# A change to a kernel

A Trainium2 kernel in Tile for eight cores. Each change is traced through the code before it is run; then its result is given, and at the end why.

## The inputs

From the reference program:

~~~python
kernel_name = 'mk_adaln_d1_jaxref_r8_f9d887'
~~~

The reference program's inputs, by name, type and shape, before any split over the cores:

~~~text
L0_attn_x: bfloat16 [4, 1024, 256]
L0_attn_Wq: bfloat16 [256, 256]
L0_attn_Wk: bfloat16 [256, 64]
L0_attn_Wv: bfloat16 [256, 64]
L0_attn_Wout: bfloat16 [256, 256]
L0_ffn_gate_w: bfloat16 [64, 256]
L0_ffn_gate_bias: bfloat16 [64]
L0_ffn_w1: bfloat16 [64, 64, 256]
L0_ffn_w2: bfloat16 [64, 256, 64]
L0_ffn_shared_up: bfloat16 [256, 256]
L0_ffn_shared_down: bfloat16 [256, 256]
L0_c: bfloat16 [4, 256]
L0_wmod: bfloat16 [256, 1536]
~~~

## The kernel

This version passes the check below.

~~~python
import numpy as np
from contextlib import ExitStack
import concourse.bass as bass
import concourse.tile as tile
from concourse import mybir
from ml_dtypes import bfloat16 as npbf16
BF = mybir.dt.bfloat16
F32 = mybir.dt.float32
ACT = mybir.ActivationFunctionType
ALU = mybir.AluOpType
def input_shard_spec():
    return {
        "L0_attn_x": (("core_a", "core_b"), None, None),
        "L0_c": (("core_a", "core_b"), None),
    }
def _consts():
    ident = np.eye(128, dtype=np.float32)
    rot = np.zeros((128, 128), np.float32)
    sel = np.zeros((128, 128), np.float32)
    e16 = np.zeros((128, 128), np.float32)
    for kh in range(4):
        o = 32 * kh
        for d in range(8):
            rot[o + d + 8, o + d] = -1.0
            rot[o + d, o + d + 8] = 1.0
        sel[o + 16, kh] = 1.0
        e16[0, o + 16] = 1.0
    frac = np.arange(0, 16, 2, dtype=np.float32) / np.float32(16)
    ts = np.float32(10000.0) ** frac
    ang = np.arange(1024, dtype=np.float32)[:, None] * (np.float32(1.0) / ts)[None, :]
    cs = np.zeros((128, 2, 1024), np.float32)
    for kh in range(4):
        for d in range(16):
            cs[32 * kh + d, 0] = np.cos(ang[:, d % 8])
            cs[32 * kh + d, 1] = np.sin(ang[:, d % 8])
        cs[32 * kh + 16, 0] = 1.0
    cs2 = np.stack([cs, np.concatenate([cs[:, :, 512:], cs[:, :, :512]], axis=2)], axis=0)
    aug = np.arange(128) % 32 == 16
    onesk = np.ones((128, 128), np.float32)
    onesk[aug, :] = 0.0
    onesk[:, aug] = 0.0
    pack = np.concatenate([ident, rot, sel, e16, onesk], axis=1).astype(npbf16)
    epsc = np.zeros((128, 7), np.float32)
    epsc[:, 0] = 1e-5
    epsc[:, 1] = 1e-6
    epsc[:, 2] = np.where(aug, 1.0, 1e-6)
    epsc[:, 3] = np.where((np.arange(128) // 32) % 2 == 0, 0.0, -30000.0)
    epsc[:, 4] = np.where((np.arange(128) // 32) % 2 == 1, 0.0, -30000.0)
    epsc[:, 5] = (np.arange(128) // 32) % 2 == 0
    epsc[:, 6] = (np.arange(128) // 32) % 2 == 1
    ex = np.zeros((128, 32, 2, 64), np.float32)
    for e in range(64):
        ex[e, e % 32, e // 32, :] = 1.0
    return ident, pack, cs2.reshape(2 * 128, 2048).astype(npbf16), epsc, ex.reshape(128, 4096).astype(npbf16)
def kernel(tc, ins, outs):
    nc = tc.nc
    P = 128
    x, c_in = ins["L0_attn_x"], ins["L0_c"]
    out = outs[0]
    ident_np, pack_np, cs_np, eps_np, ex_np = _consts()
    ident32_d = nc.inline_tensor(ident_np, name="ident32")
    pack_d = nc.inline_tensor(pack_np, name="packc")
    cs_d = nc.inline_tensor(cs_np, name="cossin")
    eps_d = nc.inline_tensor(eps_np, name="epsc")
    ex_d = nc.inline_tensor(ex_np, name="expand")
    E = mybir.EngineType
    nc.scalar.preload_act_table_set("natural_log_exp_and_others")
    pid = nc.sync.partition_id()
    half = pid % 2
    with ExitStack() as es:
        cp = es.enter_context(tc.tile_pool(name="const", bufs=1))
        wk = es.enter_context(tc.tile_pool(name="work", bufs=2))
        pp = es.enter_context(tc.tile_pool(name="probs", bufs=4))
        dr = es.enter_context(tc.tile_pool(name="dram", bufs=2, space=bass.MemoryType.DRAM))
        psS = es.enter_context(tc.psum_pool(name="psS", bufs=2))
        psA = es.enter_context(tc.psum_pool(name="psA", bufs=1))
        psH = es.enter_context(tc.psum_pool(name="psH", bufs=1))
        psY = es.enter_context(tc.psum_pool(name="psY", bufs=1))
        psM = es.enter_context(tc.psum_pool(name="psM", bufs=1))
        bank = {"a": psA, "h": psH, "y": psY, "m": psM}
        def ps(tag, shape, dt, name):
            return bank[tag].tile(shape, dt, name=name, tag=tag)
        es.enter_context(tc.manual_schedule(engines={E.PE, E.Activation, E.DVE, E.Pool, E.SP}))
        mm = nc.tensor.matmul
        cT = cp.tile([P, 2], BF, name="cT")
        with nc.allow_non_contiguous_dma(reason="tiny"):
            nc.scalar.dma_start(out=cT[:], in_=c_in[0, :].rearrange("(k p) -> p k", p=P))
        wmod = cp.tile([P, 2, 1536], BF, name="wmod")
        wmv = ins["L0_wmod"].rearrange("(k p) m -> p k m", p=P)
        nc.scalar.dma_start(out=wmod[:, :, 0:512], in_=wmv[:, :, 0:512])
        eps = cp.tile([P, 7], F32, name="eps")
        nc.scalar.dma_start(out=eps[:], in_=eps_d[:, :])
        xt = cp.tile([P, 8, 256], BF, name="xt")
        nc.sync.dma_start(out=xt[:, 0:4, :], in_=x[0, bass.ds(half * 512, 512), :].rearrange("(t p) c -> p t c", p=P))
        nc.sync.dma_start(out=xt[:, 4:8, :], in_=x[0, bass.ds((1 - half) * 512, 512), :].rearrange("(t p) c -> p t c", p=P))
        pack = cp.tile([P, 640], BF, name="pack")
        nc.sync.dma_start(out=pack[:], in_=pack_d[:, :])
        ident, rot, sel, e16, onesk = (pack[:, 128 * i : 128 * i + 128] for i in range(5))
        wkv = cp.tile([P, 2, 2, 64], BF, name="wkv")
        nc.sync.dma_start(out=wkv[:, :, 0, :], in_=ins["L0_attn_Wk"].rearrange("(k p) m -> p k m", p=P))
        wqn = cp.tile([P, 2, 256], BF, name="wqn")
        nc.sync.dma_start(out=wqn[:], in_=ins["L0_attn_Wq"].rearrange("(k p) m -> p k m", p=P))
        cs = cp.tile([P, 2, 1024], BF, name="cs")
        nc.sync.dma_start(out=cs[:].rearrange("p a b -> p (a b)"), in_=cs_d[bass.ds(half * 128, 128), :])
        nc.sync.dma_start(out=wkv[:, :, 1, :], in_=ins["L0_attn_Wv"].rearrange("(k p) m -> p k m", p=P))
        nc.sync.dma_start(out=wmod[:, :, 512:1536], in_=wmv[:, :, 512:1536])
        wo = cp.tile([P, 4, 256], BF, name="wo")
        wo_v = ins["L0_attn_Wout"].rearrange("(kh g d) c -> kh d g c", kh=4, g=4)
        ones = cp.tile([P, 512], BF, name="ones")
        nc.vector.memset(ones[:], 1.0)
        wt_ = psS.tile([P, 2, 512], F32, name="warmup", tag="s")
        def warm(n, w=None):
            for _ in range(n):
                mm(wt_[:, 0, :] if w is None else w, lhsT=ones[:, 0:128], rhs=ones[:], start=True, stop=True)
        wkp = cp.tile([P, 2, 2, 4, 32], BF, name="wkp")
        nc.vector.memset(wkp[:], 0.0)
        wq = cp.tile([P, 2, 2, 4, 4, 32], BF, name="wq")
        nc.vector.memset(wq[:], 0.0)
        nc.vector.memset(wo[:], 0.0)
        va = cp.tile([P, 8, 4, 32], BF, name="va")
        nc.gpsimd.memset(va[:], 1.0)
        for kh in range(4):
            nc.sync.dma_start(out=wo[32 * kh : 32 * kh + 16, :, :], in_=wo_v[kh])
        w2d = [dr.tile([256, 1024], BF, name=f"w2d{q}", tag=f"w2d{q}", bufs=1) for q in range(4)]
        for q in range(4):
            nc.sync.dma_start(out=w2d[q][:, :].rearrange("h (e i) -> h e i", e=16), in_=ins["L0_ffn_w2"][16 * q : 16 * q + 16].rearrange("e h i -> h e i"))
        ident32 = cp.tile([P, 128], F32, name="ident32")
        nc.sync.dma_start(out=ident32[:], in_=ident32_d[:, :])
        bias = cp.tile([P, 64], BF, name="bias")
        nc.sync.dma_start(out=bias[:], in_=ins["L0_ffn_gate_bias"][:].partition_broadcast(P))
        w1T = cp.tile([P, 2, 34 * 128], BF, name="w1T")
        w2T = cp.tile([P, 34, 256], BF, name="w2T")
        gwT = cp.tile([P, 2, 64], BF, name="gwT")
        nc.sync.dma_start_transpose(out=gwT[:], in_=ins["L0_ffn_gate_w"][:, :])
        w1f = ins["L0_ffn_w1"].rearrange("e i h -> (e i) h")
        for q in range(4):
            nc.sync.dma_start_transpose(out=w1T[:, :, q * 1024 : (q + 1) * 1024], in_=w1f[q * 1024 : (q + 1) * 1024, :])
        nc.sync.dma_start_transpose(out=w1T[:, :, 4096:4352], in_=ins["L0_ffn_shared_up"][:, :])
        nc.sync.dma_start_transpose(out=w2T[:, 32:34, :], in_=ins["L0_ffn_shared_down"][:, :])
        for q in range(4):
            nc.sync.dma_start_transpose(out=w2T[:, 8 * q : 8 * q + 8, :], in_=w2d[q][:, :])
        ex = cp.tile([P, 32, 128], BF, name="ex")
        nc.sync.dma_start(out=ex[:].rearrange("p a b -> p (a b)"), in_=ex_d[:, :])
        wkv_k = wkv[:, :, 0, :].rearrange("p k (h d) -> p k h d", h=4)
        nc.gpsimd.tensor_copy(wkp[:, :, 0, :, 0:16], wkv_k)
        nc.gpsimd.tensor_copy(wkp[:, :, 1, :, 8:16], wkv_k[:, :, :, 0:8])
        nc.gpsimd.tensor_scalar(wkp[:, :, 1, :, 0:8], wkv_k[:, :, :, 8:16], -1.0, None, op0=ALU.mult)
        sce = cp.tile([P, 2], F32, name="sce")
        nc.scalar.activation(sce[:], cT[:], ACT.Exp, scale=-1.0)
        wqv = [wqn[:, k, :].rearrange("p (h g d) -> p g h d", h=4, g=4) for k in range(2)]
        for k in range(2):
            nc.scalar.copy(wq[:, k, 0, :, :, 0:16], wqv[k])
            nc.gpsimd.tensor_copy(wq[:, k, 1, :, :, 8:16], wqv[k][:, :, :, 0:8])
            nc.gpsimd.tensor_scalar(wq[:, k, 1, :, :, 0:8], wqv[k][:, :, :, 8:16], -1.0, None, op0=ALU.mult)
        sc = cp.tile([P, 2], BF, name="sc")
        modc = cp.tile([P, 8], F32, name="modc")
        gg = cp.tile([P, 2, 256], F32, name="gg")
        wog = cp.tile([P, 4, 256], BF, name="wog")
        def modcols(lo, cols, tag):
            mps = ps(tag, [P, 4], F32, "mps")
            for j, cb_ in enumerate(cols):
                for k in range(2):
                    mm(mps[:, j : j + 1], lhsT=wmod[:, k, cb_ * 128 : cb_ * 128 + 128], rhs=sc[:, k : k + 1], start=(k == 0), stop=(k == 1))
            return lambda: (
                nc.vector.tensor_copy(modc[:, lo : lo + 2], mps[:, 0:2]),
                nc.vector.tensor_scalar(modc[:, lo + 2 : lo + 4], mps[:, 2:4], 1.0, None, op0=ALU.add),
            )
        st = cp.tile([P, 8, 6], F32, name="st")
        mv = cp.tile([P, 8, 2], F32, name="mv")
        rs = cp.tile([P, 8], F32, name="rs")
        xn = wk.tile([P, 8, 256], BF, name="xn", tag="w2r", bufs=3)
        hT = cp.tile([P, 2, 1024], BF, name="hT")
        kTh = [cp.tile([P, 1024], BF, name=f"kT{i}") for i in range(2)]
        def k_fin(i, t1, ri, lo):
            nc.vector.tensor_tensor(kTh[i][:, lo : lo + 512], t1[:, 0, :], ri[:], op=ALU.mult)
        qT = cp.tile([P, 4, 4, 128], BF, name="qT")
        def bn(t):
            nc.vector.bn_stats(st[:, t, :], xt[:, t, :])
        def ag(t):
            nc.vector.bn_aggr(mv[:, t, :], st[:, t, :])
        def rstd(hf):
            s_ = slice(hf * 4, hf * 4 + 4)
            nc.scalar.activation(rs[:, s_], mv[:, s_, 1], ACT.Ln, bias=eps[:, 0:1])
            nc.scalar.activation(rs[:, s_], rs[:, s_], ACT.Exp, scale=-0.5)
        def xnorm(u, eng):
            eng.tensor_scalar(xn[:, u, :], xt[:, u, :], mv[:, u, 0:1], rs[:, u : u + 1], op0=ALU.subtract, op1=ALU.mult)
        def transposes(hf, k, tag):
            tp = ps(tag, [P, 512], BF, "tp")
            for t in range(4):
                nc.tensor.transpose(tp[:, t * 128 : t * 128 + 128], xn[:, hf * 4 + t, k * 128 : k * 128 + 128], ident)
            return tp
        def hT_dve(hf, k, tp):
            nc.vector.tensor_scalar(hT[:, k, hf * 512 : hf * 512 + 512], tp[:], modc[:, 2 + k : 3 + k], modc[:, k : k + 1], op0=ALU.mult, op1=ALU.add)
        def hT_act(hf, k, tp):
            nc.scalar.activation(hT[:, k, hf * 512 : hf * 512 + 512], tp[:], ACT.Identity, scale=modc[:, 2 + k : 3 + k], bias=modc[:, k : k + 1])
        def kproj(hf, rt, dst):
            if rt == 0:
                mm(dst, lhsT=e16, rhs=ones[:], start=True, stop=False)
            for k in range(2):
                mm(dst, lhsT=wkp[:, k, rt, :, :].rearrange("p h d -> p (h d)"), rhs=hT[:, k, hf * 512 : hf * 512 + 512], start=(k == 0 and rt == 1), stop=(k == 1))
        def vproj(hf, tag):
            vp = ps(tag, [P, 4, 64], F32, "vp")
            for t in range(4):
                for k in range(2):
                    mm(vp[:, t, :], lhsT=hT[:, k, hf * 512 + t * 128 : hf * 512 + t * 128 + 128], rhs=wkv[:, k, 1, :], start=(k == 0), stop=(k == 1))
            return vp
        def v_evac(hf, vp):
            nc.vector.tensor_copy(va[:, hf * 4 : hf * 4 + 4, :, 0:16], vp[:].rearrange("p t (h d) -> p t h d", h=4))
        def rope_mults(nm, plain, rotd, n, w, tok0, pool_t2):
            t1 = wk.tile([P, n, w], BF, name="t1" + nm, tag="t1")
            t2 = wk.tile([P, n, w], BF, name="t2" + nm, tag="t2")
            csb = [cs[:, i, tok0 : tok0 + w].unsqueeze(1).broadcast_to([P, n, w]) for i in range(2)]
            (nc.gpsimd if pool_t2 else nc.vector).tensor_tensor(t2[:], rotd.rearrange("p (n w) -> p n w", n=n), csb[1], op=ALU.mult)
            nc.vector.tensor_tensor(t1[:], plain.rearrange("p (n w) -> p n w", n=n), csb[0], op=ALU.mult)
            return t1, t2
        def rope_sum(t1, t2, eng=None):
            (eng or nc.vector).tensor_tensor(t1[:], t1[:], t2[:], op=ALU.add)
        def sumsq(sq, n, tag, w):
            ss = ps(tag, [P, w], F32, "ss")
            for g in range(n):
                mm(ss[:], lhsT=onesk, rhs=sq[:, g * w : g * w + w], start=(g == 0), stop=(g == n - 1))
            return ss
        def rinv_ln(ss, w, dim):
            ri = wk.tile([P, w], F32, name="ri", tag=f"ri{w}", bufs=1 if w == 512 else 2)
            nc.scalar.activation(ri[:], ss[:], ACT.Ln, scale=1.0 / dim, bias=eps[:, 2:3])
            return ri
        nn = cp.tile([P, 3, 512], BF, name="nn")
        nk2 = nn[:, 0:2, :].rearrange("p a t -> p (a t)")
        nq2 = nn[:, 2, :].rearrange("p (c t) -> p c t", c=4)
        def norm2(dst, ss, ri, eng=None):
            nc.vector.tensor_tensor(dst, ss[:], ri[:], op=ALU.mult)
            (eng or nc.gpsimd).tensor_tensor(dst, dst, ri[:], op=ALU.mult)
        def rinv_exp(ri, w, off=None):
            rib = wk.tile([P, w], BF, name="rib", tag=f"rib{w}", bufs=4 if w == 128 else 2)
            nc.scalar.activation(rib[:], ri[:], ACT.Exp, scale=-0.5, bias=0.0 if off is None else eps[:, 3 + off : 4 + off])
            return rib
        s_tiles, p_tiles, av_tiles = {}, {}, {}
        def S(n, s=None):
            if n >= 64:
                return
            c, kb, hp = n // 16, (n % 16) // 2, n % 2
            if s is None:
                s = psS.tile([P, 2, 512], F32, name="s", tag="s")
            for h2 in range(2):
                o = 64 * h2
                mm(s[:, h2, :], lhsT=kTh[hp][o : o + 64, kb * 128 : kb * 128 + 128], rhs=qT[o : o + 64, c, :, :].rearrange("p g t -> p (g t)"), start=True, stop=True)
            s_tiles[n] = s
        def EXP(n):
            hp = n % 2
            if hp == 0:
                p_tiles[n // 2] = pp.tile([P, 4, 512], BF, name="pt", tag="pt")
            pt = p_tiles[n // 2]
            nc.scalar.activation(pt[:, 2 * hp : 2 * hp + 2, :], s_tiles.pop(n)[:], ACT.Exp, scale=0.25)
        def AV(kk):
            c, kb = kk // 8, kk % 8
            if kb == 0:
                av_tiles[c] = ps("a", [P, 512], F32, "av")
            av, pt = av_tiles[c], p_tiles.pop(kk)
            for kh in range(4):
                mm(av[32 * kh : 32 * kh + 32, :], lhsT=va[:, kb, kh, :], rhs=pt[:, 2 * (kh % 2) + kh // 2, :], start=(kb == 0), stop=(kb == 7), tile_position=(0, 32 * kh))
        x1s, x2bs, st_ = {}, {}, {}
        def c_avs(c):
            avs = wk.tile([P, 4, 128], BF, name="avs", tag="avs")
            nc.vector.tensor_copy(avs[:].rearrange("p g t -> p (g t)"), av_tiles.pop(c)[:])
            st_["avs"] = avs
        def c_dn(c):
            avs = st_["avs"]
            dn = ps("m", [P, 4, 4], F32, "dn")
            for g in range(4):
                mm(dn[:, g, :], lhsT=avs[:, g, :], rhs=sel[:, 0:4], start=True, stop=True)
            rec = wk.tile([P, 4, 4], F32, name="rec", tag="rec")
            nc.vector.reciprocal(rec[:], dn[:])
            recb = wk.tile([P, 4, 4, 32], BF, name="recb", tag="recb")
            nc.vector.tensor_copy(recb[:], rec[:].unsqueeze(3).broadcast_to([P, 4, 4, 32]))
            st_["recb"] = recb
        def c_db(c):
            avs, recb = st_["avs"], st_["recb"]
            db = ps("m", [P, 4, 128], F32, "db")
            for g in range(4):
                mm(db[:, g, :], lhsT=recb[:, g, :, :].rearrange("p a b -> p (a b)"), rhs=ident, start=True, stop=True)
            enc = wk.tile([P, 4, 128], BF, name="enc", tag="enc")
            nc.vector.tensor_tensor(enc[:], avs[:], db[:], op=ALU.mult)
            st_["enc"] = enc
        def c_ap(c):
            enc = st_["enc"]
            ap = ps("m", [P, 256], F32, "ap")
            for g in range(4):
                mm(ap[:], lhsT=enc[:, g, :], rhs=wog[:, g, :], start=(g == 0), stop=(g == 3))
            x1 = wk.tile([P, 256], F32, name="x1", tag="x1", bufs=3)
            nc.vector.tensor_tensor(x1[:], ap[:], xt[:, c, :], op=ALU.add)
            x1s[c] = x1
            st2 = wk.tile([P, 6], F32, name="st2", tag="st2")
            mv2 = wk.tile([P, 2], F32, name="mv2", tag="mv2")
            nc.vector.bn_stats(st2[:], x1[:])
            nc.vector.bn_aggr(mv2[:], st2[:])
            st_["mv2"] = mv2
        def c_rs(c):
            r2s = wk.tile([P, 1], F32, name="r2s", tag="r2s")
            nc.scalar.activation(r2s[:], st_["mv2"][:, 1:2], ACT.Ln, bias=eps[:, 0:1])
            nc.scalar.activation(r2s[:], r2s[:], ACT.Exp, scale=-0.5)
            st_["r2s"] = r2s
        def c_x2(c):
            x2 = wk.tile([P, 256], F32, name="x2", tag="x2", bufs=1)
            nc.vector.tensor_scalar(x2[:], x1s[c][:], st_["mv2"][:, 0:1], st_["r2s"][:], op0=ALU.subtract, op1=ALU.mult)
            st_["x2"] = x2
        def c_tp2(c):
            x2 = st_["x2"]
            if c == 3:
                tps = [ps(t_, [P, 128], F32, "tp2") for t_ in "mh"]
                tps = [t_[:] for t_ in tps]
            else:
                tp = ps("m", [P, 2, 128], F32, "tp2")
                tps = [tp[:, k, :] for k in range(2)]
            for k in range(2):
                nc.tensor.transpose(tps[k], x2[:, k * 128 : k * 128 + 128], ident32[:])
            x2f = wk.tile([P, 2, 128], F32, name="x2f", tag="x2f", bufs=1)
            x2b = wk.tile([P, 2, 128], BF, name="x2b", tag="x2b")
            for k in range(2):
                if c == 3 and k == 1:
                    nc.scalar.activation(x2f[:, k, :], tps[k], ACT.Identity, scale=modc[:, 6 + k : 7 + k], bias=modc[:, 4 + k : 5 + k])
                else:
                    nc.vector.tensor_scalar(x2f[:, k, :], tps[k], modc[:, 6 + k : 7 + k], modc[:, 4 + k : 5 + k], op0=ALU.mult, op1=ALU.add)
            if c == 3:
                nc.vector.tensor_copy(x2b[:, 0, :], x2f[:, 0, :])
                nc.scalar.copy(x2b[:, 1, :], x2f[:, 1, :])
            else:
                nc.vector.tensor_copy(x2b[:], x2f[:])
            x2bs[c] = x2b
            st_["x2f"] = x2f
        gw32 = cp.tile([P, 2, 64], F32, name="gw32")
        def c_lg(c):
            x2f = st_["x2f"]
            lg = ps("m", [P, 64], F32, "lg")
            for k in range(2):
                mm(lg[:], lhsT=x2f[:, k, :], rhs=gw32[:, k, :], start=(k == 0), stop=(k == 1))
            st_["lg"] = lg
        def c_sg(c):
            scr = wk.tile([P, 64], F32, name="scr", tag="scr")
            nc.scalar.activation(scr[:], st_["lg"][:], ACT.Exp, scale=-1.0)
            st_["scr"] = scr
        def c_r1(c):
            scr = st_["scr"]
            nc.vector.tensor_scalar(scr[:], scr[:], 1.0, None, op0=ALU.add)
            nc.vector.reciprocal(scr[:], scr[:])
            sb = wk.tile([P, 64], F32, name="sb", tag="sb")
            nc.vector.tensor_tensor(sb[:], scr[:], bias[:], op=ALU.add)
            st_["sb"] = sb
        def c_r2(c):
            sb = st_["sb"]
            t8 = wk.tile([P, 8, 8], F32, name="t8", tag="t8")
            for g in range(8):
                nc.vector.max(t8[:, g, :], sb[:, g * 8 : g * 8 + 8])
            gs = wk.tile([P, 8], F32, name="gs", tag="gs")
            nc.vector.tensor_tensor(gs[:], t8[:, :, 0], t8[:, :, 1], op=ALU.add)
            gm = wk.tile([P, 8], F32, name="gm", tag="gm")
            nc.vector.max(gm[:], gs[:])
            msk = wk.tile([P, 8], F32, name="msk", tag="msk")
            nc.vector.tensor_scalar(msk[:], gs[:], gm[:, 3:4], -1e30, op0=ALU.is_lt, op1=ALU.mult)
            st_["msk"] = msk
        def c_r3(c):
            sb, msk, scr = st_["sb"], st_["msk"], st_["scr"]
            mk = wk.tile([P, 64], F32, name="mk", tag="mk")
            nc.vector.tensor_tensor(mk[:].rearrange("p (g e) -> p g e", g=8), sb[:].rearrange("p (g e) -> p g e", g=8), msk[:].unsqueeze(2).broadcast_to([P, 8, 8]), op=ALU.add)
            m8 = wk.tile([P, 8], F32, name="m8", tag="m8")
            nc.vector.max(m8[:], mk[:])
            wd = wk.tile([P, 2, 32], BF, name="wd", tag="wd")
            sm = wk.tile([P, 1], F32, name="sm", tag="sm", bufs=3)
            nc.vector.scalar_tensor_tensor(wd[:].rearrange("p t i -> p i t"), mk[:].rearrange("p (i t) -> p i t", t=2), m8[:, 5:6], scr[:].rearrange("p (i t) -> p i t", t=2), op0=ALU.is_ge, op1=ALU.mult, accum_out=sm[:])
            st_["wd"] = wd
            sms[c] = sm
        sms = {}
        def c_sm(c):
            sm = sms[c]
            nc.vector.tensor_scalar(sm[:], sm[:], 1e-20, 0.4, op0=ALU.add, op1=ALU.mult)
            nc.vector.reciprocal(sm[:], sm[:])
        wbs = {}
        wts_all = [cp.tile([P if c == 3 else 64, 128], BF, name=f"wts{c}") for c in range(4)]
        nc.gpsimd.memset(wts_all[3][:], 0.0)
        def c_wt(c):
            wtp = ps("m", [64, 128], BF, "wtp")
            nc.tensor.transpose(wtp[:], st_["wd"][:].rearrange("p t i -> p (t i)"), ident)
            wts = wts_all[c]
            if c in (1, 2):
                nc.scalar.copy(wts[0:64, :], wtp[:])
            else:
                nc.vector.tensor_copy(wts[0:64, :], wtp[:])
            st_["wts"] = wts
            wdr = dr.tile([64, 128], BF, name="wdr", tag="wdr")
            nc.sync.dma_start(out=wdr[:], in_=wts[0:64, :])
            wb = wk.tile([P, 32, 128], BF, name="wb", tag="sqb")
            for lo, hi in ((0, 16), (16, 32)) if c < 3 else ((24, 32),):
                for t in range(2):
                    nc.sync.dma_start(
                        out=wb[64 * t : 64 * t + 64, lo:hi, :].rearrange("p i k -> p (i k)"),
                        in_=wdr[32 * t + lo : 32 * t + hi, :].rearrange("i k -> (i k)").partition_broadcast(64),
                    )
            wbs[c] = wb
        sqs, ys = {}, {}
        GR = [8, 0, 1, 2, 3, 4, 5, 6, 7]
        def mm1(c, h, j, blk):
            for k in range(2):
                mm(h[:, j, :], lhsT=w1T[:, k, blk * 128 : blk * 128 + 128], rhs=x2bs[c][:, k, :], start=(k == 0), stop=(k == 1))
        def e_up(c, i, tail=False):
            b4 = GR[i]
            nb = 4 if b4 < 8 else 2
            if tail:
                h = psS.tile([P, 4, 128], F32, name="h", tag="s")
            else:
                h = ps("h" if i % 2 == 1 or i == 8 else "y" if c == 0 else "m", [P, 4, 128], F32, "h")
            for j in range(nb):
                mm1(c, h, j, b4 * 4 + j)
            sq = wk.tile([P, 4, 128], BF, name="sq", tag="sq", bufs=14)
            if tail:
                u = wk.tile([P, 4, 128], BF, name="u", tag="u", bufs=3)
                nc.scalar.activation(u[:, 0:nb, :], h[:, 0:nb, :], ACT.Relu)
                nc.scalar.activation(sq[:, 0:nb, :], u[:, 0:nb, :], ACT.Square)
            else:
                hs_[c, i] = h
                if not on_act(c, i):
                    e_relu(c, i, sq)
            sqs[c, i] = sq
        hs_ = {}
        def on_act(c, i):
            return i % 2 == 0 and i < 8
        def e_relu(c, i, sq=None):
            nb = 4 if GR[i] < 8 else 2
            h = hs_.pop((c, i))
            sq = sqs[c, i] if sq is None else sq
            u = wk.tile([P, 4, 128], BF, name="u", tag="u", bufs=3)
            if on_act(c, i):
                nc.scalar.activation(u[:, 0:nb, :], h[:, 0:nb, :], ACT.Relu)
            else:
                nc.vector.tensor_scalar(u[:, 0:nb, :], h[:, 0:nb, :], 0.0, None, op0=ALU.max)
            (nc.vector if i % 2 == 1 else nc.gpsimd).tensor_tensor(sq[:, 0:nb, :], u[:, 0:nb, :], u[:, 0:nb, :], op=ALU.mult)
        def e_w(c, i, eng=None):
            b4 = GR[i]
            if b4 < 8:
                sq = sqs[c, i]
                (eng or nc.vector).tensor_tensor(sq[:], sq[:], wbs[c][:, b4 * 4 : b4 * 4 + 4, :], op=ALU.mult)
        def e_mm2(y, r2, j, blk, first, last):
            mm(y, lhsT=r2[:, j, :], rhs=w2T[:, blk, :], start=first, stop=last)
        gg1 = gg[:, 1, :]
        def e_down(c, i):
            b4 = GR[i]
            if i == 0:
                ys[c] = ps("y", [P, 2, 256], F32, "y")
                for j in range(2):
                    e_mm2(ys[c][:, 1, :], sqs[c, i], j, b4 * 4 + j, j == 0, j == 1)
            else:
                for j in range(4):
                    e_mm2(ys[c][:, 0, :], sqs[c, i], j, b4 * 4 + j, i == 1 and j == 0, i == 8 and j == 3)
        def e_base(c):
            t = wk.tile([P, 256], F32, name="yb", tag="yb")
            nc.vector.tensor_tensor(t[:], ys[c][:, 1, :], gg1, op=ALU.mult)
            (nc.vector if c == 3 else nc.gpsimd).tensor_tensor(t[:], t[:], x1s[c][:], op=ALU.add)
            ys[c, "b"] = t
        oall = cp.tile([P, 4, 256], BF, name="oall")
        every = [cp.tile([P, 8, 256], BF, name=f"every{c}") for c in range(4)]
        hold = {}
        def open_cc():
            hold["cc"] = es.enter_context(tc.collective(replica_groups=[list(range(8))], shared_outs=[e[:] for e in every], sems=4))
        def e_send(c):
            cc = hold["cc"]
            hold[c] = cc.remote_dma_broadcast_einops(every[c][:], oall[:, c, :], remote_sem=cc.sems[c], repeat="R p f -> S p R f")
        def e_out(c):
            yo = wk.tile([P, 256], F32, name="yo", tag="yo", bufs=1)
            nc.vector.scalar_tensor_tensor(yo[:], ys[c][:, 0, :], sms[c][:], gg1, op0=ALU.mult, op1=ALU.mult)
            nc.vector.tensor_tensor(oall[:, c, :], yo[:], ys[c, "b"][:], op=ALU.add)
            e_send(c)
        def e_store(c):
            cc = hold["cc"]
            cc.wait_inc(cc.sems[c], hold[c], acquire=[every[c][:]])
            for b in range(2):
                (nc.sync if b == 0 or c < 3 else nc.scalar).dma_start(
                    out=out[2 * b : 2 * b + 2].rearrange("b (r t p) c -> t p (b r) c", p=P, r=2)[c],
                    in_=every[c][:, 4 * b : 4 * b + 4, :],
                )
        def q_proj(c, tag):
            qp = ps(tag, [P, 4, 128], F32, "qp")
            for g in range(4):
                for k in range(2):
                    mm(qp[:, g, :], lhsT=wq[:, k, 0, g, :, :].rearrange("p h d -> p (h d)"), rhs=hT[:, k, c * 128 : c * 128 + 128], start=(k == 0), stop=(k == 1))
            raw = wk.tile([P, 512], BF, name="raw", tag="raw", bufs=3)
            nc.vector.tensor_copy(raw[:], qp[:].rearrange("p g t -> p (g t)"))
            sq = wk.tile([P, 512], BF, name="sqq", tag="sqq")
            nc.vector.tensor_tensor(sq[:], raw[:], raw[:], op=ALU.mult)
            st_["q", c] = raw, sq
        def q_ss(c, tag):
            st_["qss", c] = sumsq(st_["q", c][1], 4, tag, 128)
        def q_ri(c):
            st_["qri", c] = rinv_exp(rinv_ln(st_["qss", c], 128, 256), 128)
        def q_cs(c):
            raw = st_["q", c][0][:].rearrange("p (g t) -> p g t", g=4)
            csr = wk.tile([P, 2, 128], BF, name="csr", tag="csr")
            nc.vector.tensor_tensor(csr[:], cs[:, :, c * 128 : c * 128 + 128], st_["qri", c][:].unsqueeze(1).broadcast_to([P, 2, 128]), op=ALU.mult)
            a = wk.tile([P, 4, 128], BF, name="qa", tag="t1")
            b = wk.tile([P, 4, 128], BF, name="qb", tag="t2")
            nc.vector.tensor_tensor(b[:], raw, csr[:, 1:2, :].broadcast_to([P, 4, 128]), op=ALU.mult)
            nc.gpsimd.tensor_tensor(a[:], raw, csr[:, 0:1, :].broadcast_to([P, 4, 128]), op=ALU.mult)
            st_["qab", c] = a, b
        def q_rot(c, tag):
            a, b = st_["qab", c]
            r = ps(tag, [P, 512], F32, "rq")
            mm(r[:], lhsT=rot, rhs=b[:].rearrange("p g t -> p (g t)"), start=True, stop=True)
            nc.vector.tensor_tensor(qT[:, c, :, :].rearrange("p g t -> p (g t)"), a[:].rearrange("p g t -> p (g t)"), r[:], op=ALU.add)
        for t in range(4):
            bn(t)
        nc.vector.tensor_scalar(sce[:], sce[:], 1.0, None, op0=ALU.add)
        for t in range(4):
            ag(t)
        nc.vector.reciprocal(sce[:], sce[:])
        nc.vector.tensor_tensor(sc[:], sce[:], cT[:], op=ALU.mult)
        rstd(0)
        warm(13)
        mod0 = modcols(0, [0, 1, 2, 3], "a")
        warm(4)
        bn(4)
        mod0()
        for u in range(4):
            xnorm(u, nc.vector)
        tp0 = transposes(0, 0, "h")
        tp1 = transposes(0, 1, "m")
        bn(5)
        hT_dve(0, 0, tp0)
        hT_act(0, 1, tp1)
        for t in (6, 7):
            bn(t)
        for t in range(4, 8):
            ag(t)
        rstd(1)
        warm(4)
        kp0 = psS.tile([P, 2, 512], F32, name="kp0", tag="s")
        kproj(0, 0, kp0[:, 0, :])
        sqk = wk.tile([P, 512], BF, name="sqk", tag="sqq")
        nc.scalar.activation(sqk[:], kp0[:, 0, :], ACT.Square)
        kr0 = ps("y", [P, 512], F32, "kr0")
        kproj(0, 1, kr0[:])
        qp0 = psS.tile([P, 2, 512], F32, name="qp0", tag="s")
        qr0 = ps("a", [P, 512], F32, "qr0")
        def qproj0(rt, dst):
            for g in range(4):
                for k in range(2):
                    mm(dst[:, g * 128 : g * 128 + 128], lhsT=wq[:, k, rt, g, :, :].rearrange("p h d -> p (h d)"), rhs=hT[:, k, 0:128], start=(k == 0), stop=(k == 1))
        qproj0(0, qp0[:, 0, :])
        ssk = sumsq(sqk, 1, "h", 512)
        sqq = wk.tile([P, 512], BF, name="sqq0", tag="sqq")
        nc.scalar.activation(sqq[:], qp0[:, 0, :], ACT.Square)
        k1, k2 = rope_mults("k", kp0[:, 0, :], kr0[:], 1, 512, 0, False)
        lnk = rinv_ln(ssk, 512, 64)
        qproj0(1, qr0[:])
        ssq = sumsq(sqq, 4, "m", 128)
        rope_sum(k1, k2, nc.gpsimd)
        rika = rinv_exp(lnk, 512, 0)
        lnq = rinv_ln(ssq, 128, 256)
        riq = rinv_exp(lnq, 128)
        rikb = rinv_exp(lnk, 512, 1)
        q1, q2 = rope_mults("q", qp0[:, 0, :], qr0[:], 4, 128, 0, False)
        rope_sum(q1, q2)
        k_fin(0, k1, rika, 0)
        nc.vector.tensor_tensor(qT[:, 0, :, :], q1[:], riq[:].unsqueeze(1).broadcast_to([P, 4, 128]), op=ALU.mult)
        k_fin(1, k1, rikb, 0)
        for u in range(4, 8):
            xnorm(u, nc.gpsimd if u % 2 == 0 else nc.vector)
        vp0 = vproj(0, "y")
        w2_ = ps("a", [P, 512], F32, "warm2")
        norm2(nq2[:, 0, :], ssq, riq)
        warm(5, w2_[:])
        S(0)
        S(1)
        tp2 = transposes(1, 0, "m")
        tp3 = transposes(1, 1, "a")
        v_evac(0, vp0)
        hT_dve(1, 0, tp2)
        hT_dve(1, 1, tp3)
        norm2(nk2[:, 0:512], ssk, rika)
        fill = {}
        post, mid = {}, {}
        def at(n, *fs):
            fill.setdefault(n, []).extend(fs)
        def late(n, *fs):
            post.setdefault(n, []).extend(fs)
        K1 = {}
        def k1_plain():
            K1["p"] = ps("y", [P, 512], F32, "kp1")
            kproj(1, 0, K1["p"][:])
            K1["sq"] = wk.tile([P, 512], BF, name="sqk1", tag="sqq")
        def k1_rot():
            K1["r"] = ps("m", [P, 512], F32, "kr1")
            kproj(1, 1, K1["r"][:])
        def k1_sq():
            nc.scalar.activation(K1["sq"][:], K1["p"][:], ACT.Square)
        def k1_mult():
            K1["t"] = rope_mults("k1", K1["p"][:], K1["r"][:], 1, 512, 512, False)
            rope_sum(*K1["t"], nc.gpsimd)
        def k1_ss():
            K1["ss"] = sumsq(K1["sq"], 1, "h", 512)
        def k1_ri():
            ln = rinv_ln(K1["ss"], 512, 64)
            K1["ri"] = rinv_exp(ln, 512)
            nc.vector.tensor_tensor(nk2[:, 512:1024], K1["ss"][:], K1["ri"][:], op=ALU.mult)
        def k1_norm():
            nc.gpsimd.tensor_tensor(nk2[:, 512:1024], nk2[:, 512:1024], K1["ri"][:], op=ALU.mult)
        def k1_fin():
            t = K1["t"][0][:, 0, :]
            nc.vector.tensor_tensor(t, t, K1["ri"][:], op=ALU.mult)
            for i in range(2):
                nc.vector.tensor_scalar(kTh[i][:, 512:1024], t, eps[:, 5 + i : 6 + i], None, op0=ALU.mult)
        def v1():
            v_evac(1, vproj(1, "y"))
        late(0, k1_plain)
        at(1, k1_rot)
        at(2, k1_sq, k1_mult)
        late(2, k1_ss)
        at(3, k1_ri)
        late(3, v1)
        at(4, k1_fin, k1_norm)
        G = {}
        def mod1():
            modcols(4, [6, 7, 8, 9], "h")()
        def mod0b():
            scb = cp.tile([P, 2, 128], BF, name="scb")
            nc.vector.tensor_copy(scb[:], sc[:].unsqueeze(2).broadcast_to([P, 2, 128]))
            G["scb"] = scb
        def mod2():
            gps = ps("h", [P, 512], F32, "gps")
            for j, base in enumerate((512, 1280)):
                for k in range(2):
                    mm(gps[:, j * 256 : j * 256 + 256], lhsT=G["scb"][:, k, :], rhs=wmod[:, k, base : base + 256], start=(k == 0), stop=(k == 1))
            nc.vector.tensor_copy(gab, gps[:])
        gab = gg[:].rearrange("p a b -> p (a b)")
        def mod3a():
            gsg = wk.tile([P, 512], F32, name="gsg", tag="ri512", bufs=1)
            nc.vector.tensor_scalar(gsg[:], gab, 0.0, 2.0, op0=ALU.is_ge, op1=ALU.mult)
            nc.vector.tensor_scalar(gsg[:], gsg[:], -1.0, None, op0=ALU.add)
            G["gsg"] = gsg
        def mod3b():
            nc.vector.tensor_tensor(gab, gab, G["gsg"][:], op=ALU.mult)
        def mod3c():
            nc.vector.scalar_tensor_tensor(gab, gab, 0.25, G["gsg"][:], op0=ALU.max, op1=ALU.mult)
        unsafe = {}
        def fold_k():
            nc.vector.tensor_tensor(nn[0:1, 1, :], nn[0:1, 0, :], nn[0:1, 1, :], op=ALU.max)
        def fold_k2():
            for w in (256, 128):
                nc.vector.tensor_tensor(nn[0:1, 1, 0:w], nn[0:1, 1, 0:w], nn[0:1, 1, w : 2 * w], op=ALU.max)
        def fold_q(c):
            nc.vector.tensor_tensor(nq2[0:1, 0, :], nq2[0:1, 0, :], nq2[0:1, c, :], op=ALU.max)
        def flag():
            mx = cp.tile([P, 2], F32, name="mx")
            nc.vector.tensor_reduce(out=mx[0:1, :], in_=nn[0:1, 1:3, 0:128], axis=mybir.AxisListType.X, op=ALU.max)
            fl = cp.tile([1, 1], mybir.dt.int32, name="fl")
            nc.vector.tensor_scalar(fl[:], mx[0:1, 0:1], mx[0:1, 1:2], 102400.0, op0=ALU.mult, op1=ALU.is_gt)
            unsafe["fl"] = fl
        def guard():
            rv = nc.values_load(unsafe["fl"][0:1, 0:1], engines=GE, min_val=0, max_val=1)
            with tc.If(rv > 0):
                subtract_max()
        GE = mybir.ALL_ENGINES
        def subtract_max():
            sh, sm_ = ps("h", [P, 512], F32, "sh"), ps("m", [P, 512], F32, "sm_")
            mx = wk.tile([P, 16, 4, 2], F32, name="mxall", tag="yo", bufs=1)
            qf = qT[:].rearrange("p c g t -> p (c g t)")
            qm = wk.tile([P, 2, 128], BF, name="qm", tag="csr")
            nc.vector.memset(qm[:], 0.0)
            with tc.For_i(0, 16, 1) as cg:
                for h2 in range(2):
                    o = 64 * h2
                    nc.vector.tensor_copy(qm[o : o + 64, h2, :], qf[o : o + 64, bass.ds(cg * 128, 128)])
                for kh in range(4):
                    for i, s_ in enumerate((sh, sm_)):
                        mm(s_[:], lhsT=qm[:, kh // 2, :], rhs=kTh[kh % 2][:, 512 * i : 512 * i + 512], start=True, stop=True)
                        nc.vector.tensor_reduce(out=mx[:, bass.ds(cg, 1), kh, i : i + 1], in_=s_[:].unsqueeze(1), axis=mybir.AxisListType.X, op=ALU.max)
            nm = wk.tile([P, 16, 4, 32], BF, name="nm", tag="w2r", bufs=3)
            nc.vector.memset(nm[:], 0.0)
            nc.vector.tensor_tensor(mx[:, :, :, 0], mx[:, :, :, 0], mx[:, :, :, 1], op=ALU.max)
            nc.vector.tensor_scalar(nm[:, :, :, 16], mx[:, :, :, 0], -1.0, None, op0=ALU.mult)
            for c in range(4):
                for g in range(4):
                    mm(sh[:, g * 128 : g * 128 + 128], lhsT=nm[:, 4 * c + g, :, :].rearrange("p a b -> p (a b)"), rhs=ident, start=True, stop=True)
                nc.vector.tensor_tensor(qT[:, c, :, :].rearrange("p g t -> p (g t)"), qT[:, c, :, :].rearrange("p g t -> p (g t)"), sh[:], op=ALU.add)
            ptg = wk.tile([P, 4, 512], BF, name="ptg", tag="w2r", bufs=3)
            for kb in range(8):
                pt = p_tiles[kb] if kb >= 6 else ptg
                for kh in range(4):
                    s_ = (sh, sm_)[kh % 2]
                    o = 64 * (kh // 2)
                    mm(s_[:], lhsT=kTh[kh % 2][o : o + 64, kb * 128 : kb * 128 + 128], rhs=qT[o : o + 64, 0, :, :].rearrange("p g t -> p (g t)"), start=True, stop=True)
                    nc.scalar.activation(pt[:, 2 * (kh % 2) + kh // 2, :], s_[:], ACT.Exp, scale=0.25)
                for start, stop in [(False, True), (True, False)] if kb == 0 else [(False, False)] if kb < 6 else []:
                    for kh in range(4):
                        mm(av_tiles[0][32 * kh : 32 * kh + 32, :], lhsT=va[:, kb, kh, :], rhs=pt[:, 2 * (kh % 2) + kh // 2, :], start=start, stop=stop, tile_position=(0, 32 * kh))
            S(16, s_tiles[16])
        def mod4():
            nc.gpsimd.tensor_tensor(wog[:], wo[:], gg[:, 0:1, :].broadcast_to([P, 4, 256]), op=ALU.mult)
        W = {}
        def keep_warm(k):
            if "t" not in W:
                W["t"] = ps("y", [P, 512], F32, "warm4")
            warm(k, W["t"][:])
        for n, k in ((13, 1), (14, 1), (15, 1), (16, 1), (17, 1), (18, 1), (19, 1), (20, 1), (21, 1)):
            at(n, lambda k=k: keep_warm(k))
        for c, n, tag in ((1, 3, "m"), (2, 4, "y"), (3, 6, "h")):
            late(n, lambda c=c, tag=tag: q_proj(c, tag))
            late(n + 2, lambda c=c, tag=tag: q_ss(c, tag))
            at(n + 4, lambda c=c: q_ri(c), lambda c=c: q_cs(c), lambda c=c: norm2(nq2[:, c, :], st_["qss", c], st_["qri", c], nc.vector if c == 3 else None))
            late(n + (7 if c == 3 else 6), lambda c=c, tag=tag: q_rot(c, tag))
        at(1, mod0b)
        late(3, mod1)
        late(5, mod2)
        at(6, mod3a)
        at(5, fold_k)
        at(11, fold_k2, lambda: fold_q(1), lambda: fold_q(2), lambda: fold_q(3), flag)
        at(15, guard, mod3b, mod3c, mod4)
        at(18, lambda: nc.gpsimd.tensor_copy(gw32[:], gwT[:]))
        at(21, open_cc)
        for c in range(3):
            B = 16 * (c + 1)
            F = lambda f, c=c: (lambda: f(c))
            late(B - 1, F(c_avs))
            late(B + 0, F(c_dn))
            d = 1 if c == 0 else 0
            late(B + 1 + d, F(c_db))
            late(B + 2 + d, F(c_ap))
            at(B + 5 + d, F(c_rs), F(c_x2))
            late(B + 5 + d, F(c_tp2))
            late(B + 6 + d, F(c_lg))
            at(B + 8 + d, F(c_sg), F(c_r1))
            at(B + 9 + d, F(c_r2))
            at(B + 10 + d, F(c_r3))
            mid[B + 11 + d] = [F(c_wt)]
            at(B + 13 + d, F(c_sm))
            for i in range(9 if c < 2 else 6):
                n = B + 8 + i
                at(n, lambda c=c, i=i: e_up(c, i))
                if on_act(c, i):
                    at(n + 1, lambda c=c, i=i: e_relu(c, i))
            if c < 2:
                for i in range(9):
                    n = B + 16 + i
                    at(n - (i % 2 == 0), lambda c=c, i=i: e_w(c, i, nc.gpsimd if i % 2 == 0 else None))
                    at(n + 1, lambda c=c, i=i: e_down(c, i))
                at(B + 26, F(e_base))
                at(B + 27, F(e_out))
        at(55, lambda: e_store(0))
        for n in range(64):
            EXP(n)
            for f in fill.get(n, []):
                f()
            S(n + 2)
            for f in mid.get(n, []):
                f()
            if n % 4 == 3:
                AV((n - 3) // 2)
                AV((n - 1) // 2)
            for f in post.get(n, []):
                f()
        us = []
        pair = {}
        def wexp(wts, b4, dst):
            for j in range(4):
                mm(dst[:, j, :], lhsT=ex[:, b4 * 4 + j, :], rhs=wts[:], start=True, stop=True)
            return dst
        def up(b8):
            nb = 8 if b8 < 4 else 2
            h = psS.tile([P, 8, 128], F32, name="hs", tag="s")
            for j in range(nb):
                mm1(3, h, j, b8 * 8 + j)
            if len(us) % 2 == 0:
                pair["t"] = wk.tile([P, 2, 8, 128], BF, name="ut", tag="w2r", bufs=3)
            u = pair["t"][:, len(us) % 2, 0:nb, :]
            nc.scalar.activation(u, h[:, 0:nb, :], ACT.Relu)
            us.append(u)
        c_avs(3)
        wa_ = ps("a", [P, 512], F32, "warm3")
        e_up(2, 6, True)
        e_up(2, 7, True)
        c_dn(3)
        e_up(2, 8, True)
        e_down(2, 0)
        e_w(2, 1)
        e_w(2, 2, nc.gpsimd)
        c_db(3)
        e_w(2, 4, nc.gpsimd)
        e_w(2, 3)
        e_down(2, 1)
        e_down(2, 2)
        c_ap(3)
        e_w(2, 6, nc.gpsimd)
        c_rs(3)
        e_w(2, 5)
        e_down(2, 3)
        e_down(2, 4)
        e_down(2, 5)
        c_x2(3)
        e_w(2, 7)
        c_tp2(3)
        e_down(2, 6)
        e_w(2, 8)
        e_down(2, 7)
        c_lg(3)
        c_sg(3)
        up(4)
        c_r1(3)
        e_down(2, 8)
        e_store(1)
        yo2 = wk.tile([P, 256], F32, name="yo2", tag="yo", bufs=1)
        nc.scalar.activation(yo2[:], ys[2][:, 0, :], ACT.Identity, scale=sms[2][:])
        yb2 = wk.tile([P, 256], F32, name="yb2", tag="yb")
        nc.scalar.copy(yb2[:], ys[2][:, 1, :])
        nc.gpsimd.tensor_tensor(yo2[:], yo2[:], yb2[:], op=ALU.add)
        nc.gpsimd.tensor_tensor(yo2[:], yo2[:], gg1, op=ALU.mult)
        nc.gpsimd.tensor_tensor(oall[:, 2, :], yo2[:], x1s[2][:], op=ALU.add)
        e_send(2)
        nc.gpsimd.tensor_tensor(us[0], us[0], us[0], op=ALU.mult)
        up(0)
        up(1)
        c_r2(3)
        up(2)
        c_r3(3)
        nc.vector.tensor_tensor(us[1], us[1], us[1], op=ALU.mult)
        c_wt(3)
        up(3)
        nc.gpsimd.tensor_tensor(us[3], us[3], us[3], op=ALU.mult)
        nc.vector.tensor_tensor(us[2], us[2], us[2], op=ALU.mult)
        e_store(2)
        wts3 = st_["wts"]
        pend = {}
        def wnew(b4):
            pend[b4] = wexp(wts3, b4, ps("hma"[b4 % 3], [P, 4, 128], F32, "wbp"))
        def wmul(b4):
            wbp = pend.pop(b4) if b4 < 6 else wbs[3][:, 4 * b4 : 4 * b4 + 4, :]
            r2 = us[1 + b4 // 2][:, (b4 % 2) * 4 : (b4 % 2) * 4 + 4, :]
            if b4 == 4:
                wsb = wk.tile([P, 4, 128], BF, name="wsb", tag="wsb")
                nc.scalar.copy(wsb[:], wbp[:])
                wbp = wsb
            nc.vector.tensor_tensor(r2, r2, wbp if b4 > 5 else wbp[:], op=ALU.mult)
        def down(b4):
            r2 = us[1 + b4 // 2][:, (b4 % 2) * 4 : (b4 % 2) * 4 + 4, :]
            for j in range(4):
                e_mm2(yt[:, 0, :], r2, j, b4 * 4 + j, b4 == 0 and j == 0, b4 == 7 and j == 3)
        yt = ps("y", [P, 2, 256], F32, "y")
        ysh = psS.tile([P, 2, 256], F32, name="ysh", tag="s")
        ys[3] = ysh
        wnew(0)
        wnew(1)
        for j in range(2):
            e_mm2(ysh[:, 1, :], us[0], j, 32 + j, j == 0, j == 1)
        nc.scalar.activation(us[4], us[4], ACT.Square)
        wmul(0)
        wnew(2)
        wmul(1)
        for b4 in range(8):
            if b4 + 3 < 6:
                wnew(b4 + 3)
            down(b4)
            if b4 + 2 < 8:
                wmul(b4 + 2)
            if b4 == 5:
                c_sm(3)
                e_base(3)
                ys[3] = yt
        e_out(3)
        e_store(3)
~~~

## The check

Each version is built for the chip and then run in the instruction-level simulator with its race detector on. The run must end, and the outputs must be finite and agree with the reference within bounds. A version can fail by a data race, a semaphore race, a deadlock, NaN or inf, wrong values, a read of memory that it has not written, or a refusal by the build. The simulator fills memory that was never written with NaN and refuses most reads of bytes that still belong to an earlier tile. Tile gives a tile its slot at its first write; tiles of one tag take their slots in the order in which the code first writes them, while other ready work may be reordered; a deadlock over slots is found when the kernel is built. The race detector takes semaphore waits and drains, with what follows from them, as order. Queue order serves between TensorE's matmuls and transposes, except in the row-tile case below; on another engine it does not order a compute instruction's write after an earlier compute instruction's read, whatever the distance. It also counts as data races, when nothing orders them, two engines on one PSUM bank and 32-partition quadrant, reads included; two matmuls from different row tiles of one tiling mode into one bank and quadrant; and two Pool instructions in which different Q7 cores both read or both write the same 16 partitions, the cores being counted from each operand's start partition. A wait on an engine's compute instruction covers its earlier compute instructions. Most reads of SBUF or PSUM bytes last written under another tensor's name are refused, padding included.

## Change 1, to the kernel above

~~~diff
--- before.py
+++ after.py
@@ -700,7 +700,7 @@
         for n, k in ((13, 1), (14, 1), (15, 1), (16, 1), (17, 1), (18, 1), (19, 1), (20, 1), (21, 1)):
             at(n, lambda k=k: keep_warm(k))
         for c, n, tag in ((1, 3, "m"), (2, 4, "y"), (3, 6, "h")):
-            late(n, lambda c=c, tag=tag: q_proj(c, tag))
+            late(n, lambda c=c, tag=tag: q_proj(c, "m" if c == 3 else tag))
             late(n + 2, lambda c=c, tag=tag: q_ss(c, tag))
             at(n + 4, lambda c=c: q_ri(c), lambda c=c: q_cs(c), lambda c=c: norm2(nq2[:, c, :], st_["qss", c], st_["qri", c], nc.vector if c == 3 else None))
             late(n + (7 if c == 3 else 6), lambda c=c, tag=tag: q_rot(c, tag))
@@ -708,7 +708,7 @@
         late(3, mod1)
         late(5, mod2)
         at(6, mod3a)
-        at(5, fold_k)
+        at(7, fold_k)
         at(11, fold_k2, lambda: fold_q(1), lambda: fold_q(2), lambda: fold_q(3), flag)
         at(15, guard, mod3b, mod3c, mod4)
         at(18, lambda: nc.gpsimd.tensor_copy(gw32[:], gwT[:]))
~~~

### Trace

1. Hunk one alters only `q_proj(c, "m" if c == 3 else tag)`. For c=3 the tile `qp` [P,4,128] F32 (2 KiB, one bank) moves from tag "h" (psH, bufs=1) to tag "m" (psM, bufs=1); `q_ss` and `q_rot` for c=3 stay on "h". Hunk two moves `fold_k` (row 0 of `nn`, blocks 0 and 1) from `at(5)` to `at(7)`.

2. The slot calendar follows from `EXP(n)`, then `fill`, `S(n+2)`, `mid`, `AV`, `post`. Tag "m", in code order:
   - n=1: `kr1` is written by `k1_rot`, last read by `k1_mult` at n=2.
   - post 3: `qp` for c=1, read by the `raw` copy in the same call.
   - post 5: `ss` for c=1, written by `late(n + 2, ... q_ss(c, tag))`.
   - post 6: now `qp` for c=3.
   - post 9: `rq` for c=1.
   - post 16: `dn`.

3. When is `ss` for c=1 last read? `at(n + 4, ...)` with n=3 gives n=7. There `q_ri(1)` reads it on ScalarE through `nc.scalar.activation(ri[:], ss[:], ACT.Ln, ...)`, and `norm2(nq2[:, 1, :], st_["qss", 1], ...)` reads it on VectorE through `nc.vector.tensor_tensor(dst, ss[:], ri[:], op=ALU.mult)`. Both come after post 6 in the code, so the new tile's first write falls between the old tile's write and its two reads.

4. Could the new tile take another slot? `psM` is `tc.psum_pool(name="psM", bufs=1)`, and every user carries the one tag "m". There is one slot, so the first matmul of `qp(3)` must follow the release of `ss(1)`, which depends on both reads at n=7. This is no stale read or unordered overwrite, because the slot wait orders it.

5. Can that wait be met on TensorE and ScalarE alone? `S(7)` was issued at n=5 and `S(8)` at n=6, both ahead of `qp(3)`. `EXP(7)` has its scores, and the Ln of `ss(1)` follows it with sums written in post 5. ScalarE can therefore reach its read while TensorE stands at `qp(3)`. No cycle on that side.

6. VectorE: `q_proj(3)` continues in post 6 with `nc.vector.tensor_copy(raw[:], qp[:]...)` and `nc.vector.tensor_tensor(sq[:], raw[:], raw[:], ...)`. The copy waits for the matmuls of `qp(3)`. The VectorE product of `norm2(1)` comes at n=7, behind that copy. The Trainium skill's PSUM page calls the VectorE queue strict FIFO, so a later product cannot overtake a copy that is already queued and waiting.

7. Might the scheduler place `norm2(1)` first, as other ready work? The kernel enters `tc.manual_schedule(engines={E.PE, E.Activation, E.DVE, E.Pool, E.SP})`, which names VectorE and TensorE among its engines. By that name and the hand-placed `at`/`late` calendar, the written order is each engine's order. The body of that call is not printed, which leaves a small doubt. With written order the ring is: `qp(3)` matmul waits for `norm2(1)` on VectorE; `norm2(1)` stands behind the `raw(3)` copy; the copy waits for `qp(3)`.

8. Does the c=2 chain have the same shape? `qp(2)` is post 4 on "y", `ss(2)` post 6, read at n=8; the next "y" tile is `rq(2)` in post 10. It is clear. For c=3, `ss(3)` takes "h" in post 8 and is read at n=10, and `rq(3)` comes in post 13. On "h" the former `qp(3)` followed `gps` of post 5, whose copy is in `mod2` itself. Only the new placement cuts through a live tile.

9. Is the moved `fold_k` harmful? It takes the maximum of `nn[0:1, 0, :]` and `nn[0:1, 1, :]` into block 1. Block 0 is written by `norm2(nk2[:, 0:512], ...)` before the loop; block 1 by `k1_ri` at n=3 and `k1_norm` on GpSimd at n=4. Its reader `fold_k2` is at n=11. At n=7 it follows the writers and precedes the reader, and `norm2(1)` touches only block 2. The Pool-to-VectorE dependency goes through named tiles, which Tile tracks. This hunk closes.

10. Operands stay legal: `qp` fills one bank, and VectorE reads one PSUM tensor per instruction. The expected first failure is the slot cycle on tag "m", met in the build's scheduling before any value exists; a pass would need VectorE work to be reordered despite the manual schedule. Forecast: deadlock.

Verdict before the run: it deadlocks (chance of passing: 5 in 100).

### Result

The version deadlocked.

~~~text
concourse.bass_interp.DeadlockException: Deadlock detected!
Tile qp_528 (needed by I-529, InstMatmult from kernel.py::482) is waiting for a slot of tag 'm' of pool 'psM' (bufs=1); all of that tag's slots are held by ss_504.
If the tiles on a line above must be live at the same time, raise bufs= for their tag or give some of them another tag.
Core 0, ins I-530, InstMatmult from kernel.py::482 deadlocked waiting for instruction I-529, InstMatmult from kernel.py::482 to start in instruction I-530
Core 0, ins I-531, InstMatmult from kernel.py::482 deadlocked waiting for instruction I-530, InstMatmult from kernel.py::482 to start in instruction I-531
Core 0, ins I-535, InstMatmult from kernel.py::482 deadlocked waiting for instruction I-530, InstMatmult from kernels/tile_own_f
~~~

## Trying a fix

Steps 3 to 7 found it: `qp_528` is c=3's tile, needed by I-529 at `kernel.py::482`, and `ss_504` is c=1's sums. This repair places the new tile's first write after both n=7 reads. The message's last line is cut.

~~~diff
--- before.py
+++ after.py
@@ -701,5 +701,5 @@
             at(n, lambda k=k: keep_warm(k))
         for c, n, tag in ((1, 3, "m"), (2, 4, "y"), (3, 6, "h")):
-            late(n, lambda c=c, tag=tag: q_proj(c, "m" if c == 3 else tag))
+            late(n + (c == 3), lambda c=c, tag=tag: q_proj(c, "m" if c == 3 else tag))
             late(n + 2, lambda c=c, tag=tag: q_ss(c, tag))
             at(n + 4, lambda c=c: q_ri(c), lambda c=c: q_cs(c), lambda c=c: norm2(nq2[:, c, :], st_["qss", c], st_["qri", c], nc.vector if c == 3 else None))
~~~

`q_proj(3)` now runs in post 7, after the Ln and the `norm2` product have read `ss(1)`. Its own copy frees "m" before `rq(1)` in post 9, and `q_ss(3)` in post 8 still finds `sq` written. Tag `raw` has three slots, and `sqq` reuses a tile read in post 5. `fold_k` stays at 7, between its writers and `fold_k2`. No second slot cycle shows in the calendar; an overlooked dependency is the remaining risk. Chance of passing: 94 in 100.

The patched version passed the check.

The run confirms that the new slot order can be met, and no second fault showed; the patched version was not run on a chip. The patch cures the fault for the check. Both parts of the change stay. What it gives up is one step of distance between `q_proj(3)` and `q_ss(3)`.

## Why change 1 failed

The rule that decides the case comes from the rules printed in the check: a tile gets its slot at its first write, and tiles of one tag are first written in code order. The slot is free again only after the last access to the tile before, here the two reads of `ss(1)` at n=7. Before the change `qp(3)` followed `gps` on "h", whose copy stands inside `mod2` in post 5, so no read of the older tile stood behind a wait on the newer one.

On a chip. The build stops while the instructions are being ordered, so no program exists and nothing reaches a chip.

The trace in hindsight. The forecast was right. Steps 3 to 7 decided it, and they hold. Step 2's list of tag "m" leaves out `sm_`, which `subtract_max` takes under `guard` at n=15, between `rq` for c=1 and `dn`; it comes after the ring and does not bear on it. Step 7 rested partly on the unprinted body of `tc.manual_schedule`; the deadlock agrees with the written order being kept, though the printed message breaks off before any VectorE instruction. Step 9's clearance of `at(7, fold_k)` is supported: the patched version leaves that line in place and passed. Step 8's clearance of `ss(3)` and `rq(3)` on "h" also fits that pass.

To carry over. When a tile is moved to another tag of a one-slot pool under a manual schedule, list that tag's tiles by first write and check that no read of the previous tile, on any engine, has to wait, through its engine's order or through data, for the new tile's first write.
